# A change to a kernel

A Trainium2 kernel in raw Bass. Each change is traced through the code before it is run; then its result is given, and at the end why.

## The inputs

From the reference program:

~~~python
kernel_name = 'mk_macaron_d2_jaxref_r8_6c8524'
~~~

The reference program's inputs, by name, type and shape:

~~~text
L0_attn_x: float32 [2, 512, 512]
L0_attn_w_attn: float32 [1536, 512]
L0_attn_w_proj: float32 [512, 512]
L0_attn_adapter_wte: float32 [10, 512]
L0_attn_gating: float32 [1]
L0_ffn_W: float32 [512, 512]
L0_ffn_b: float32 [512]
L0_ffn_A: float32 [512, 32]
L0_ffn_Bmat: float32 [32, 512]
L0_ffn_LiMEs: float32 [8, 32]
L1_attn_wq: float32 [4096, 512]
L1_attn_wk: float32 [1024, 512]
L1_attn_wv: float32 [1024, 512]
L1_attn_wo: float32 [512, 4096]
L1_ffn_gate_w: float32 [16, 512]
L1_ffn_w_gate_up: float32 [16, 256, 512]
L1_ffn_w_down: float32 [16, 512, 128]
L1_ffn_shared_w_gate_up: float32 [1024, 512]
L1_ffn_shared_w_down: float32 [512, 512]
~~~

## The kernel

This version passes the check below. Parts that the changes do not touch are left out, as marked.

~~~python
from contextlib import ExitStack
import numpy as np
import concourse.bass as bass
from concourse import mybir
F32 = mybir.dt.float32
F32R = mybir.dt.float32r
BF16 = mybir.dt.bfloat16
U32 = mybir.dt.uint32
ALU = mybir.AluOpType
ACT = mybir.ActivationFunctionType
AX = mybir.AxisListType.X
RMAX = bass.bass_isa.ReduceOp.max
P = 128
B, T, C = 2, 512, 512
NT = B * T // P
TB = T // P
KC = C // P
H0, HD0, AK = 32, 16, 10
GH = P // HD0
NG0 = H0 // GH
PAIRS = GH // 2
# ... lines 22 to 38 left out
    def sb(self, name, shape, dt=F32):
        return self.ctx.enter_context(self.nc.sbuf_tensor(f"{self.name}_{name}", shape, dt))
    def ps(self, name, shape, dt=F32):
        return self.ctx.enter_context(self.nc.psum_tensor(f"{self.name}_{name}", shape, dt))
    def sem(self, name):
        Stage.used.append(self.nc.alloc_semaphore(f"{self.name}_{name}"))
        return Stage.used[-1]
def wait(eng, sem, count):
    if not (isinstance(count, int) and count <= 0):
        eng.wait_ge(sem, count)
# ... lines 49 to 57 left out
def spread(ap, shape):
    return ap.unsqueeze(len(shape) - 1).broadcast_to(shape)
# ... lines 60 to 125 left out
def lime_ffn_stage(nc, env, dram, name):
    x, xhi, xlo, ident = env["x"], env["xhi"], env["xlo"], env["ident"]
    with ExitStack() as ctx:
# ... lines 129 to 134 left out
        peak, peaks, scale = s.sb("peak", [P, 4]), s.sb("peaks", [P, 4]), s.sb("scale", [P, 2])
# ... lines 136 to 142 left out
        bank = [s.ps(f"bank{n}", [P, 512]) for n in range(8)]
# ... lines 144 to 289 left out
def moe_stage(nc, env, dram, name):
    x, xhi, xlo, ident = env["x"], env["xhi"], env["xlo"], env["ident"]
    NC = KC * 2 * MI + C
    with ExitStack() as ctx:
# ... lines 294 to 319 left out
        with nc.Block() as block:
            @block.sync
            def _(sp):
# ... lines 323 to 326 left out
                with sp.Fori(0, last_pair) as i:
                    for slot in range(2):
                        wait(sp, wlo_ready[slot], i + 1)
                        sp.dma_start(raw[slot][:, :], dram["moe_w"][bass.ds(2 * i + 2 + slot, 1), :, :].rearrange("a p n -> p (a n)")).then_inc(loaded[slot], 16)
# ... lines 331 to 361 left out
            def _(act):
                def split_hi(slot, n, downs):
                    wait(act, loaded[slot], 16 * n + 16)
                    wait(act, down_ready, downs)
                    act.activation(whi[slot][:, :], raw[slot][:, :], ACT.Copy).then_inc(whi_ready[slot], 1)
                def body(i):
                    last = isinstance(i, int) and i == last_pair
                    for j, (slot, half) in enumerate(STEPS):
# ... lines 370 to 374 left out
                        act.activation(ahi[half][:, :], prod[half][:, :], ACT.Copy).then_inc(ahi_ready, 1)
# ... lines 376 to 382 left out
            def _(pool):
                def split_lo(slot, n):
                    wait(pool, whi_ready[slot], n + 1)
                    pool.tensor_tensor(wlo[slot][:, :], raw[slot][:, :], whi[slot][:, :], ALU.subtract).then_inc(wlo_ready[slot], 1)
# ... lines 387 to 390 left out
            def _(dve):
                def body(i):
                    def add(j):
                        slot, half = STEPS[j]
                        for t in range(TB):
# ... lines 396 to 398 left out
                            dve.scalar_tensor_tensor(out=x[:, tile, :], in0=down[t][:, :],
                                                     scalar=comb[:, tile, bass.ds(2 * i + slot, 1)], in1=x[:, tile, :],
                                                     op0=ALU.mult, op1=ALU.add).then_inc(added[t], 1)
                    for j, (slot, half) in enumerate(STEPS):
# ... lines 403 to 405 left out
                        dve.tensor_tensor(prod[half][:, :], sil[half][:, :], up[half][:, :], ALU.mult).then_inc(prod_ready[half], 1)
                        wait(dve, ahi_ready, 4 * i + j + 1)
                        dve.tensor_tensor(alo[half][:, :], prod[half][:, :], ahi[half][:, :], ALU.subtract).then_inc(alo_ready, 1)
# ... lines 409 to 412 left out
def router_stage(nc, env, dram, name, comb):
    xhi, xlo, ident = env["xhi"], env["xlo"], env["ident"]
    with ExitStack() as ctx:
# ... lines 416 to 421 left out
        one, two = s.sb("one", [P, NT, E1]), s.sb("two", [P, NT, E1])
        mx, sm, rs = s.sb("mx", [P, NT]), s.sb("sm", [P, NT]), s.sb("rs", [P, NT])
        top, at, atf = s.sb("top", [P, NT, 8]), s.sb("at", [P, NT, 8], U32), s.sb("atf", [P, NT, 8])
# ... lines 425 to 430 left out
        with nc.Block() as block:
# ... lines 432 to 451 left out
            def _(act):
                act.wait_ge(loaded, 32)
                act.activation(ghi[:, :, :], gw[:, :, :], ACT.Copy).then_inc(ghi_ready, 1)
                act.wait_ge(logit_ready, 1)
                act.activation(ex[:, :, :], lg[:, :, :], ACT.Exp).then_inc(exp_ready, 1)
            @block.vector
            def _(dve):
# ... lines 459 to 466 left out
                dve.tensor_tensor(glo[:, :, :], gw[:, :, :], ghi[:, :, :], ALU.subtract).then_inc(glo_ready, 1)
# ... lines 468 to 472 left out
                dve.tensor_tensor(lg[:, :, :], lp[:, :, :], spread(mx[:, :], [P, NT, E1]), ALU.subtract).then_inc(logit_ready, 1)
# ... lines 474 to 481 left out
                for t in range(NT):
                    dve.max_index(at[:, t, :], top[:, t, :], pr[:, t, :]).then_inc(route, 1)
# ... lines 484 to 495 left out
def gqa_stage(nc, env, dram, name):
    x, xhi, xlo, ident = env["x"], env["xhi"], env["xlo"], env["ident"]
    SCALE = float(D1) ** -0.5
    NU = B * G1
    with ExitStack() as ctx:
# ... lines 501 to 528 left out
        pthi_ready, ptlo_ready, out_ready = s.sem("pthi_ready"), s.sem("ptlo_ready"), s.sem("out_ready")
        ohi_ready, olo_ready = s.sem("ohi_ready"), s.sem("olo_ready")
# ... lines 531 to 535 left out
        def final(g):
            return isinstance(g, int) and g == LAST
# ... lines 538 to 543 left out
        def out_tile(u):
            at = (u - 5) % NU
            return at // TB, at % TB
        with nc.Block() as block:
            @block.sync
            def _(sp):
                for k in ("kv", "q", "o"):
                    sp.dma_start(raw[k][:, :], dram["gqa_" + k][0]).then_inc(loaded[k], 16)
                with sp.Fori(0, LAST) as g:
                    for k in ("kv", "q", "o"):
                        wait(sp, wlo_ready[k], pieces[k] * (g + 1))
                        sp.dma_start(raw[k][:, :], dram["gqa_" + k][bass.ds(g + 1, 1), :, :].rearrange("a p n -> p (a n)")).then_inc(loaded[k], 16)
            @block.tensor
            def _(pe):
# ... lines 558 to 576 left out
                def q_part(g, u, k):
                    b, head = divmod(u, G1)
                    if k == 0:
                        wait(pe, qlo_ready, NU * g + u)
# ... lines 581 to 586 left out
                def scores(g, u, t):
                    b, n = u // G1, 4 * u + t
                    if t == 0:
                        wait(pe, qlo_ready, NU * g + u + 1)
# ... lines 591 to 602 left out
                def values(g, u):
                    b = u // G1
                    wait(pe, ptlo_ready, QT * g + 4 * u + 4)
                    wait(pe, olo_ready, NU * g + u - 1)
                    if u % G1 == 0:
                        wait(pe, vlo_ready, 2 * g + b + 1)
                    for k in range(TB):
                        last = three_passes(pe, outp[u % 2][:, :], col(vhi, b * TB + k), col(vlo, b * TB + k),
                                            pthi[:, k, :], ptlo[:, k, :], k == 0, k == TB - 1)
                    last.then_inc(out_ready, 1)
                def out_projection(g, u):
                    b, t = out_tile(u)
                    of = g if u >= 5 else g - 1
                    wait(pe, olo_ready, NU * of + G1 * (b + 1))
# ... lines 617 to 686 left out
            def _(act):
                def split_hi(k, n, piece=0):
                    wait(act, loaded[k], 16 * n + 16)
                    w = parts[k] // pieces[k]
                    act.activation(col(whi[k], piece, w), col(raw[k], piece, w), ACT.Copy).then_inc(whi_ready[k], 1)
                def q_hi(g, u):
                    wait(act, q_ready, NU * g + u + 1)
                    act.activation(qhi[u % 2][:, :], qbank[:, :], ACT.Copy, scale=SCALE).then_inc(qhi_ready, 1)
                def k_hi(n, half):
                    wait(act, k_ready, n)
                    act.activation(col(khi, half, T), sbank[:, :], ACT.Copy).then_inc(khi_ready, 1)
                def v_copy(n):
                    wait(act, v_ready, n)
                    act.activation(vt[:, :], sbank[:, :], ACT.Copy).then_inc(v_copied, 1)
                def v_hi(n, half):
                    wait(act, vt_ready, n)
                    act.activation(col(vhi, half, T), sbank[:, :], ACT.Copy).then_inc(vhi_ready, 1)
                def turned_hi(g, u, t):
                    wait(act, turned_ready, QT * g + 4 * u + t + 1)
                    act.activation(pthi[:, :, t * P:(t + 1) * P], turned[t % 2][:, :].rearrange("p (k q) -> p k q", k=TB),
                                   ACT.Copy).then_inc(pthi_ready, 1)
                def out_hi(g, u):
                    wait(act, out_ready, NU * g + u + 1)
                    act.activation(ohi[:, u, :], outp[u % 2][:, :], ACT.Copy).then_inc(ohi_ready, 1)
# ... lines 711 to 761 left out
            def _(pool):
                def split_lo(k, n, piece=0):
                    wait(pool, whi_ready[k], pieces[k] * n + piece + 1)
                    w = parts[k] // pieces[k]
                    pool.tensor_tensor(col(wlo[k], piece, w), col(raw[k], piece, w), col(whi[k], piece, w),
                                       ALU.subtract).then_inc(wlo_ready[k], 1)
                def body(g):
                    for u in range(NU):
                        for t in range(TB):
                            slot = u % 2 * TB + t
                            wait(pool, rinv_ready, QT * g + 4 * u + t + 1)
                            pool.tensor_tensor(prob[u % 2][:, t, :], prob[u % 2][:, t, :],
                                               rinv[:, slot:slot + 1].broadcast_to([P, T]), ALU.mult).then_inc(norm_ready, 1)
# ... lines 775 to 786 left out
            def _(dve):
                def q_lo(g, u):
                    wait(dve, qhi_ready, NU * g + u + 1)
                    dve.scalar_tensor_tensor(out=qlo[u % 2][:, :], in0=qbank[:, :], scalar=SCALE, in1=qhi[u % 2][:, :],
                                             op0=ALU.mult, op1=ALU.subtract).then_inc(qlo_ready, 1)
                def k_lo(n, half):
                    wait(dve, khi_ready, n)
                    dve.tensor_tensor(col(klo, half, T), sbank[:, :], col(khi, half, T), ALU.subtract).then_inc(klo_ready, 1)
                def v_lo(n, half):
                    wait(dve, vhi_ready, n)
                    dve.tensor_tensor(col(vlo, half, T), sbank[:, :], col(vhi, half, T), ALU.subtract).then_inc(vlo_ready, 1)
                def turned_lo(g, u, t):
                    wait(dve, pthi_ready, QT * g + 4 * u + t + 1)
                    dve.tensor_tensor(ptlo[:, :, t * P:(t + 1) * P], turned[t % 2][:, :].rearrange("p (k q) -> p k q", k=TB),
                                      pthi[:, :, t * P:(t + 1) * P], ALU.subtract).then_inc(ptlo_ready, 1)
                def out_lo(g, u):
                    wait(dve, ohi_ready, NU * g + u + 1)
                    dve.tensor_tensor(olo[:, u, :], outp[u % 2][:, :], ohi[:, u, :], ALU.subtract).then_inc(olo_ready, 1)
# ... lines 805 to 808 left out
                def inverse(g, u, t):
                    slot = u % 2 * TB + t
                    wait(dve, exp_ready, QT * g + 4 * u + t + 1)
                    dve.reciprocal(rinv[:, slot:slot + 1], rsum[:, slot:slot + 1]).then_inc(rinv_ready, 1)
# ... lines 813 to 853 left out
def adapter_attention_stage(nc, env, dram, name):
    with ExitStack() as ctx:
        s = Stage(nc, ctx, name)
        q, k, v = (s.sb(n, [P, NG0 * B, TB, P]) for n in "qkv")
        ak, av = s.sb("ak", [GH * AK, NG0, P]), s.sb("av", [GH * AK, NG0, P])
# ... lines 859 to 861 left out
def qkv_block(nc, env, dram, name, q, k, v, ak, av):
    xhi, xlo = env["xhi"], env["xlo"]
    with ExitStack() as ctx:
# ... lines 865 to 878 left out
        half = HD0 // 2
# ... lines 880 to 882 left out
        with nc.Block() as block:
            @block.sync
            def _(sp):
                for c in range(2):
                    sp.dma_start(raw[c][:, :, :], dram["w_attn"][:, :, c * C:(c + 1) * C]).then_inc(loaded[c], 16)
# ... lines 888 to 890 left out
                sp.dma_start(raw[0][:, :, :], dram["w_attn"][:, :, 2 * C:3 * C]).then_inc(loaded[2], 16)
            @block.tensor
            def _(pe):
                rots = plains = 0
                for c in range(3):
# ... lines 896 to 899 left out
                    for t in range(NT + (c > 0)):
# ... lines 901 to 910 left out
                        else:
                            out, ready = plain[plains % 2], plain_ready
                            out = out[0:GH * AK, :] if adapter else out[:, :]
# ... lines 914 to 921 left out
            def _(act):
                def split(c, wait):
                    act.wait_ge(loaded[c], 16)
                    wait()
                    act.activation(whi[c % 2][:, :, :], raw[c % 2][:, :, :], ACT.Copy).then_inc(whi_ready, 1)
# ... lines 927 to 929 left out
                act.activation(pre_hi[:, :, :], pre[:, :, :], ACT.Copy).then_inc(pre_hi_ready, 1)
                split(2, lambda: act.wait_ge(rot_ready, NT))
                act.wait_ge(plain_ready, 1)
                act.activation(ak[:, :, :], plain[0][0:GH * AK, :].rearrange("p (g f) -> p g f", f=P), ACT.Copy).then_inc(plain_taken, 1)
                for t in range(NT):
                    act.wait_ge(plain_ready, t + 2)
                    act.activation(place(v, t), plain[(t + 1) % 2][:, :].rearrange("p (g f) -> p g f", f=P), ACT.Copy).then_inc(plain_taken, 1)
                act.wait_ge(plain_ready, NT + 2)
                act.activation(av[:, :, :], plain[(NT + 1) % 2][0:GH * AK, :].rearrange("p (g f) -> p g f", f=P), ACT.Copy)
            @block.gpsimd
            def _(pool):
                for n in range(2 * NT):
                    dst, t = (q, k)[n // NT], n % NT
                    pool.wait_ge(turned, 3 * (n + 1))
                    pool.tensor_tensor(place(dst, t), tc[n % 2][:, :, :].rearrange("p (g h) d -> p g (h d)", g=NG0),
                                       ts[n % 2][:, :, :].rearrange("p (g h) d -> p g (h d)", g=NG0), ALU.add).then_inc(summed, 1)
            @block.vector
            def _(dve):
                def split(c):
                    dve.wait_ge(whi_ready, c + 1)
                    dve.tensor_tensor(wlo[c % 2][:, :, :], raw[c % 2][:, :, :], whi[c % 2][:, :, :], ALU.subtract).then_inc(wlo_ready, 1)
# ... lines 951 to 953 left out
                dve.tensor_tensor(pre_lo[:, :, :], pre[:, :, :], pre_hi[:, :, :], ALU.subtract).then_inc(pre_lo_ready, 1)
                for n in range(2 * NT):
                    c, t = divmod(n, NT)
                    tt, bank = t % TB, rot[n % 4][:, :].rearrange("p (h d) -> p h d", d=HD0)
                    if n == NT:
                        split(2)
                    cos = rope[:, 2 * c, tt, :].unsqueeze(1).broadcast_to([P, H0, HD0])
                    sin = rope[:, 2 * c + 1, tt, :].unsqueeze(1).broadcast_to([P, H0, HD0])
# ... lines 962 to 964 left out
                    dve.tensor_tensor(tc[n % 2][:, :, :], bank, cos, ALU.mult).then_inc(turned, 1)
                    dve.tensor_tensor(ts[n % 2][:, :, 0:half], bank[:, :, half:HD0], sin[:, :, 0:half], ALU.mult).then_inc(turned, 1)
                    dve.tensor_tensor(ts[n % 2][:, :, half:HD0], bank[:, :, 0:half], sin[:, :, half:HD0], ALU.mult).then_inc(turned, 1)
def heads_block(nc, env, dram, name, q, k, v, ak, av):
    xhi, xlo, ident = env["xhi"], env["xlo"], env["ident"]
    NU = 2 * NG0 * B
    HU = GH // 2
    SL = 4
    XROW = 3 * HD0
# ... lines 974 to 976 left out
    NAG = TB * GH
    PLACE = [0, 2, 1, 3]
    with ExitStack() as ctx:
        s = Stage(nc, ctx, name)
        qe = [s.sb(f"qe{n}", [P, TB, 2, SL, HD0], F32R) for n in range(2)]
        ke = [s.sb(f"ke{n}", [P, TB, 2, SL, HD0], F32R) for n in range(2)]
        qt, kt = (s.sb(n, [P, 8, T], F32R) for n in ("qt", "kt"))
        slab_at = [4 * sum(WIDE[:kn]) for kn in range(TB)]
        slabs = s.sb("slabs", [P, 4 * sum(WIDE)])
        vz = [s.sb(f"vz{n}", [P, TB, GH, 32]) for n in range(2)]
        akt, akt_all = s.sb("akt", [P, PAIRS, 2 * AK], F32R), s.sb("akt_all", [P, NG0, PAIRS * 2 * AK], F32R)
        avb = s.sb("avb", [GH * AK, P])
        nmx = [s.sb(f"nmx{n}", [P, 2, TB]) for n in range(2)]
        nsp = [s.sb(f"nsp{n}", [P, 2, 2, TB], F32R) for n in range(2)]
# ... lines 991 to 997 stand in the diff
        dump = [s.sb(f"dump{n}", [P, T]) for n in range(2)]
        pairmask, headmask, gating = s.sb("pairmask", [P, 2 * AK]), s.sb("headmask", [GH * AK, P]), s.sb("gating", [P, 1])
        score = [s.ps(f"score{n}", [P, 512]) for n in range(2)]
        across = [s.ps(f"across{n}", [P, 512]) for n in range(3)]
        outp, prep, misc = s.ps("outp", [P, 512]), s.ps("prep", [P, 512]), s.ps("misc", [P, 512])
        c_loaded, cleared = s.sem("c_loaded"), s.sem("cleared")
        built, turned, copied = s.sem("built"), s.sem("turned"), s.sem("copied")
        score_ready, maxed, split_ready = s.sem("score_ready"), s.sem("maxed"), s.sem("split_ready")
        shift_ready, shift_copied = s.sem("shift_ready"), s.sem("shift_copied")
        shift_loaded = [s.sem(f"shift_loaded{n}") for n in range(2)]
# ... lines 1008 to 1014 stand in the diff
        NCONST = 4
        NCLEAR = 8
        ake = slabs[0:2 * AK, 0:NG0 * GH * SL * HD0].rearrange("p (n s d) -> p n s d", s=SL, d=HD0)
        def slab(kn):
            return slabs[:, slab_at[kn]:slab_at[kn] + 4 * WIDE[kn]].rearrange("p (h w) -> p h w", h=4)
        def rows(i):
            return slice(64 * i, 64 * i + 64)
        class Turn:
            def __init__(self, n):
                self.n = n
            def unit(self, d=0):
                return self.n + d
            def pair(self, d, ab):
                return 2 * (self.n + d) + ab
            def has(self, d=0):
                return 0 <= self.n + d < NU
            def slot(self, d, ab):
                return (self.n + d) % 4 * 2 + ab
            def half(self, d=0):
                return (self.n + d) % 2
            def group(self, d=0):
                return (self.n + d) // 2
            def buf(self, d=0):
                return (self.n + d) // 2 % 2
        def pipeline(turn):
            for n in range(-3, NU + 2):
                turn(Turn(n))
        with nc.Block() as block:
            @block.sync
            def _(sp):
                for tile, src in ((maskrow[:, T - P:T], "causal"), (pairmask[:, :], "pairmask"), (headmask[:, :], "headmask"), (gating[:, :], "gating")):
                    sp.dma_start(tile, dram[src]).then_inc(c_loaded, 16)
                def shift(u, d, ab):
                    m = u.pair(d, ab)
                    wait(sp, shift_copied, m + 1)
                    wait(sp, copied, 2 * m + 2)
                    for n in range(4):
                        at = 64 * (n // 2) + XROW + n % 2
                        sp.dma_start(qt[at:at + 1, u.slot(d, ab), :].bitcast(F32),
# ... lines 1054 to 1058 left out
                pipeline(turn)
            @block.tensor
            def _(pe):
                def turn_pair(u, d, ab, which):
                    m = u.pair(d, ab)
# ... lines 1064 to 1071 stand in the diff
                def scores(u, d, ab, use):
                    m, slot = u.pair(d, ab), u.slot(d, ab)
                    r, bank = rows(use % 2), score[use % 2]
                    if use == 0:
                        wait(pe, copied, 2 * m + 2)
                    wait(pe, maxed, 8 * m + MAXED[use - 2] if use >= 2 else 8 * m - 8 + MAXED[use + 4])
                    for t in ((0, 2), (3,), (1,))[use // 2]:
                        at = P if t == 2 else 0
                        last = pe.matmul(bank[:, at:at + (t + 1) * P], qt[r, slot, t * P:(t + 1) * P], kt[r, slot, 0:(t + 1) * P], start=True, stop=True)
                    last.then_inc(score_ready, 1)
# ... lines 1082 to 1088 stand in the diff
                    if two < 2:
                        wait(pe, shift_loaded[two], 64 * (u.unit() + 1))
                    w = WIDE[kn]
                    for n in range(2):
                        wait(pe, exp_ready, 12 * u.unit() + 2 * two + n - 2)
                        if kn < 2:
                            ab = two % 2
                            pe.matmul(across[(2 * two + n) % 3][:, 0:w], kt[rows(n), u.slot(0, ab), kn * P:(kn + 1) * P],
                                      qt[rows(n), u.slot(0, ab), kn * P:T], start=True, stop=True).then_inc(across_ready, 1)
                    if kn >= 2:
                        for ab in range(2):
                            for n in range(2):
                                last = pe.matmul(across[(2 * two + n) % 3][:, ab * w:ab * w + w], kt[rows(n), u.slot(0, ab), kn * P:(kn + 1) * P],
                                                 qt[rows(n), u.slot(0, ab), kn * P:T], start=True, stop=True)
                                if ab == 1:
                                    last.then_inc(across_ready, 1)
                def values(u, d, kn):
                    wait(pe, kept, 4 * u.unit(d) + kn + 1)
                    if kn == 0:
                        wait(pe, vz_ones, 2)
                        wait(pe, vz_built, u.group(d) + 1)
                        wait(pe, ot_copied, u.unit(d))
                    for h in range(HU):
                        last = pe.matmul(outp[32 * h:32 * h + 32, kn * P:T], vz[u.buf(d)][:, kn, u.half(d) * HU + h, :], slab(kn)[:, PLACE[h], :],
# ... lines 1113 to 1140 stand in the diff
                    last.then_inc(apt_ready, 1)
                def final(u):
                    n = u.group(-3)
                    wait(pe, normed, 2 * n + 2)
                    wait(pe, apt_copied, n + 1)
                    wait(pe, avb_built, n + 1)
                    pe.matmul(misc[:, :], avb[:, :], apt[:, :], start=True, stop=False)
                    for t in range(TB):
                        last = pe.matmul(misc[:, t * P:(t + 1) * P], ytok[:, t, :], ident[:, :], start=False, stop=t == TB - 1)
                    last.then_inc(out_ready, 1)
                def turn(u):
                    for two in range(6):
                        ab, use = ((1, 2 * two) if two < 3 else (0, 2 * two - 6))
                        d = 1 if two < 3 else 2
                        if u.has(d):
                            scores(u, d, ab, use)
                        if u.has():
                            crossed(u, two)
                        if u.has(d):
                            scores(u, d, ab, use + 1)
                        if two == 0:
                            if u.has(2):
# ... lines 1163 to 1195 stand in the diff
                                        ident[0:2 * AK, 0:2 * AK])
                last.then_inc(aket_ready, 1)
                wait(pe, akt_ready, 1)
                wait(pe, cleared, NCLEAR)
                pipeline(turn)
            @block.scalar
            def _(act):
                def turned_copy(u, d, ab, which):
                    m = u.pair(d, ab)
                    wait(act, turned, 2 * m + which + 1)
                    act.activation((qt, kt)[which][:, u.slot(d, ab), :], prep[:, :], ACT.Copy).then_inc(copied, 1)
                def shift_copy(u, ab):
                    m = u.pair(1, ab)
                    wait(act, shift_ready, m + 1)
                    wait(act, shift_loaded[ab], 64 * u.unit(1))
                    act.activation(xrow[ab][:, :], prep[0:16, 0:P], ACT.Copy, scale=-1.0).then_inc(shift_copied, 1)
                def exps(u, two):
                    kn = 0 if two < 2 else 1 if two < 4 else two - 2
                    wait(act, pv_done, 4 * u.unit(-1) + kn + 1)
                    w = WIDE[kn]
                    for n in range(2):
                        use = 2 * two + n
                        wait(act, across_ready, 12 * u.unit() + use + 1)
                        if kn < 2:
                            dst, src = slab(kn)[:, 2 * n + two % 2, :], across[use % 3][:, 0:w]
                        else:
                            dst, src = slab(kn)[:, 2 * n:2 * n + 2, :], across[use % 3][:, 0:2 * w].rearrange("p (h w) -> p h w", h=2)
                        act.activation(dst, src, ACT.Exp).then_inc(exp_ready, 1)
                def out_copy(u):
                    wait(act, pv_done, 4 * u.unit(-1) + 4)
                    wait(act, token_ready, u.unit(-1))
                    act.activation(ot[:, :], outp[:, :], ACT.Copy).then_inc(ot_copied, 1)
                def turn(u):
# ... lines 1229 to 1264 stand in the diff
                    act.activation(ake[:, :, slot, :].bitcast(F32R), src, ACT.Copy).then_inc(ake_step, 1)
                wait(act, akt_ready, 1)
                pipeline(turn)
            @block.gpsimd
            def _(pool):
                def expand(u, d, ab, which):
                    m, n = u.pair(d, ab), u.group(d)
                    h = (u.half(d) * HU + 2 * ab) * HD0
                    src = (q, k)[which][:, bass.ds(n, 1), :, h:h + 2 * HD0].rearrange("p a t (h d) -> p (a t) h d", d=HD0)
                    dst = (qe, ke)[which][ab]
                    wait(pool, turned, 2 * m - 3 + which)
                    for slot in ((0, 2), (0, 1))[which]:
                        pool.tensor_copy(dst[:, :, :, slot, :], src).then_inc(built, 1)
                    wait(pool, built, 6 * m + 3 * which + 1)
                    pool.tensor_tensor(dst[:, :, :, 1 + which, :], src, dst[:, :, :, 0, :].bitcast(F32), ALU.subtract).then_inc(built, 1)
                def split(u, ab):
# ... lines 1281 to 1285 left out
                    pool.tensor_tensor(nsp[ab][:, :, 1, :], nmx[ab][:, :, :], nsp[ab][:, :, 0, :].bitcast(F32), ALU.subtract).then_inc(split_ready, 1)
                def keep(u, d, kn):
                    wait(pool, exp_ready, 12 * u.unit(d) + ENDS[kn])
                    at = slab(kn)[:, :, 0:P]
                    pool.affine_select(at, at, [[0, 4], [1, P]], ALU.is_ge, 0.0, base=0, channel_multiplier=-1).then_inc(kept, 1)
                def value_tiles(u):
                    n = u.group(1)
                    wait(pool, pv_done, 8 * n - 8)
                    wait(pool, vz_ones, 2)
                    pool.tensor_copy(vz[u.buf(1)][:, :, :, 0:HD0], v[:, bass.ds(n, 1), :, :].rearrange("p a t (h d) -> p (a t) h d", d=HD0)).then_inc(vz_built, 1)
                def turn(u):
                    if u.has(-1):
                        keep(u, -1, 3)
                    if u.has(1):
                        split(u, 0)
                    if u.has(2):
                        expand(u, 2, 1, 0)
# ... lines 1303 to 1311 stand in the diff
                        split(u, 1)
                    if u.has(3):
                        expand(u, 3, 0, 0)
                    if u.has():
                        keep(u, 0, 1)
                    if u.has(3):
                        expand(u, 3, 0, 1)
                    if u.has():
                        keep(u, 0, 2)
                    if u.half() and u.has(1):
                        value_tiles(u)
# ... lines 1323 to 1332 stand in the diff
                for a in ke:
                    pool.memset(a[:, :, :, 3, 0:2].bitcast(F32), 1.0).then_inc(cleared, 1)
                for a in ke:
                    pool.memset(a[:, :, :, 3, 2:HD0].bitcast(F32), 0.0).then_inc(cleared, 1)
                pool.memset(ake[:, :, 3, :], 0.0).then_inc(cleared, 1)
                pool.memset(maskrow[:, 0:T - P], 0.0).then_inc(cleared, 1)
                for a in vz:
# ... lines 1340 to 1345 stand in the diff
                def maxes(u, d, ab, use):
                    m = u.pair(d, ab)
                    if use == 0:
                        wait(dve, split_ready, 2 * m - 2)
                    wait(dve, score_ready, 6 * m + use + 1)
                    for n, t in enumerate(((0, 2), (3,), (1,))[use // 2]):
                        at, w = P if t == 2 else 0, (t + 1) * P
                        done = 8 * m + (MAXED[use - 1] if use else 0) + n
                        wait(dve, maxed, done - 1)
# ... lines 1355 to 1387 stand in the diff
                        d = 1 if two < 3 else 2
# ... lines 1389 to 1408 stand in the diff
                dve.tensor_tensor(akt_all[:, :, :].rearrange("p g (a n) -> p (g a) n", n=2 * AK),
                                  misc[:, 0:NG0 * PAIRS * 2 * AK].rearrange("p (a n) -> p a n", n=2 * AK),
                                  pairmask[:, :].unsqueeze(1).broadcast_to([P, NG0 * PAIRS, 2 * AK]), ALU.mult).then_inc(akt_ready, 1)
                pipeline(turn)
def projection_block(nc, env, dram, name):
    x, xhi, xlo = env["x"], env["xhi"], env["xlo"]
    with ExitStack() as ctx:
        s = Stage(nc, ctx, name)
        raw, whi, wlo = s.sb("raw", [P, KC, C]), s.sb("whi", [P, KC, C], F32R), s.sb("wlo", [P, KC, C], F32R)
        bank = [s.ps(f"bank{n}", [P, C]) for n in range(4)]
        loaded, whi_ready, wlo_ready, out_ready, added = (s.sem(n) for n in ("loaded", "whi_ready", "wlo_ready", "out_ready", "added"))
        with nc.Block() as block:
# ... lines 1421 to 1424 left out
            def _(act):
                act.wait_ge(loaded, 16)
                act.activation(whi[:, :, :], raw[:, :, :], ACT.Copy).then_inc(whi_ready, 1)
            @block.tensor
            def _(pe):
                pe.wait_ge(wlo_ready, 1)
                for t in range(NT):
                    if t >= 4:
                        pe.wait_ge(added, t - 3)
                    tok = slice(t * P, (t + 1) * P)
# ... lines 1435 to 1437 left out
                    last.then_inc(out_ready, 1)
            @block.vector
            def _(dve):
                dve.wait_ge(whi_ready, 1)
                dve.tensor_tensor(wlo[:, :, :], raw[:, :, :], whi[:, :, :], ALU.subtract).then_inc(wlo_ready, 1)
                for t in range(NT):
                    dve.wait_ge(out_ready, t + 1)
# ... lines 1445 to 1454 left out
def macaron_kernel(nc, dram, out, stages=None):
    with ExitStack() as ctx:
        s = Stage(nc, ctx, "all")
        env = {"x": s.sb("x", [P, NT, C]), "ident": s.sb("ident", [P, P]),
# ... lines 1459 to 1468 left out
def constants():
    f = np.float32
    causal = np.where(np.arange(P)[None, :] <= np.arange(P)[:, None], f(0), f(-3e38)).astype(f)
    theta = (f(1) / f(10000.0) ** (np.arange(0, HD0, 2, dtype=f) / f(HD0))).astype(f)
    angle = np.outer(np.arange(T, dtype=f), theta).astype(f)
    angle = np.concatenate([angle, angle], 1).astype(np.float64)
    sign = np.where(np.arange(HD0) < HD0 // 2, -1.0, 1.0)
    cos, sin = np.cos(angle), np.sin(angle) * sign
    rope = np.stack([cos * 0.25, sin * 0.25, cos, sin]).astype(f).reshape(4, TB, P, HD0).transpose(2, 0, 1, 3)
    rows = np.arange(P)[:, None]
    return {
# ... lines 1480 to 1485 left out
        "pairmask": (rows // 64 == np.arange(2 * AK)[None, :] // AK).astype(f),
        "headmask": (np.arange(GH * AK)[:, None] // AK == np.arange(P)[None, :] // HD0).astype(f),
# ... lines 1488 to 1523 left out
~~~

## The check

Each version is built for the chip and then run in the instruction-level simulator with its race detector on. The run must end, and the outputs must be finite and agree with the reference within bounds. A version can fail by a data race, a semaphore race, a deadlock, NaN or inf, wrong values, a read of memory that it has not written, or a refusal by the build. The simulator fills memory that was never written with NaN and refuses most reads of bytes that still belong to an earlier tile.

## Change 1, to the kernel above

~~~diff
--- before.py
+++ after.py
@@ -991,7 +991,8 @@
         xrow = [s.sb(f"xrow{n}", [16, P], F32R) for n in range(2)]
         ot, ytok = s.sb("ot", [P, T]), s.sb("ytok", [P, TB, P])
         rinv = s.sb("rinv", [P, TB * HU])
-        amax, asum, ainv, ginv = (s.sb(n, [P, NAG]) for n in ("amax", "asum", "ainv", "ginv"))
+        amax, asum, ainv = (s.sb(n, [P, NAG]) for n in ("amax", "asum", "ainv"))
+        gatemask = s.sb("gatemask", [GH * AK, P])
         asub, aprob = (s.sb(n, [P, NAG, AK]) for n in ("asub", "aprob"))
         apt = s.sb("apt", [GH * AK, T])
         maskrow = s.sb("maskrow", [P, T])
@@ -1008,7 +1009,8 @@
         across_ready, exp_ready, kept, pv_done = s.sem("across_ready"), s.sem("exp_ready"), s.sem("kept"), s.sem("pv_done")
         vz_ones, vz_built, ot_copied, token_ready, inverted, normed = (s.sem(n) for n in ("vz_ones", "vz_built", "ot_copied", "token_ready", "inverted", "normed"))
         ake_step, aket_ready, akt_ready, akt_built, avb_built = (s.sem(n) for n in ("ake_step", "aket_ready", "akt_ready", "akt_built", "avb_built"))
-        ascore_ready, astep, asub_ready, aexp_ready, ginv_ready = (s.sem(n) for n in ("ascore_ready", "astep", "asub_ready", "aexp_ready", "ginv_ready"))
+        ascore_ready, astep, asub_ready, aexp_ready, inverse_ready = (s.sem(n) for n in ("ascore_ready", "astep", "asub_ready", "aexp_ready", "inverse_ready"))
+        gated = s.sem("gated")
         aprob_ready, apt_ready, apt_copied = s.sem("aprob_ready"), s.sem("apt_ready"), s.sem("apt_copied")
         out_ready, ohi_ready, olo_ready = s.sem("out_ready"), s.sem("ohi_ready"), s.sem("olo_ready")
         xh, xl = (a[:, :, :].rearrange("p k n -> p (k n)") for a in (xhi, xlo))
@@ -1064,8 +1066,8 @@
                     src = (qe, ke)[which][ab]
                     wait(pe, built, 6 * m + 3 + 3 * which)
                     wait(pe, copied, 2 * m + which)
-                    if which == 1:
-                        wait(pe, shift_copied, m - 1)
+                    if which == 0:
+                        wait(pe, shift_copied, m - 2)
                     for t in range(TB):
                         last = pe.transpose(prep[:, t * P:(t + 1) * P], src[:, t, :, :, :].rearrange("p h s d -> p (h s d)").bitcast(F32), ident[:, :])
                     last.then_inc(turned, 1)
@@ -1082,7 +1084,7 @@
                 def shift_turn(u, ab):
                     m = u.pair(1, ab)
                     wait(pe, split_ready, 2 * m + 2)
-                    wait(pe, copied, 2 * m + 5 if u.has(2) else 4 * NU)
+                    wait(pe, copied, 2 * m + 6 if u.has(2) else 4 * NU)
                     pe.transpose(prep[0:16, 0:P], nsp[ab][:, :, :, :].rearrange("p i s t -> p (i s t)").bitcast(F32), ident[:, :]).then_inc(shift_ready, 1)
                 def crossed(u, two):
                     kn = 0 if two < 2 else 1 if two < 4 else two - 2
@@ -1113,28 +1115,37 @@
                                          start=kn == 0, stop=kn == TB - 1)
                     last.then_inc(pv_done, 1)
                 def tokens(u):
-                    wait(pe, ot_copied, u.unit(-1) + 1)
-                    if u.half(-1):
-                        wait(pe, apt_copied, u.group(-1) + 1)
+                    n = u.unit(-2)
+                    wait(pe, ot_copied, n + 1)
+                    if u.half():
+                        wait(pe, asub_ready, min((n + 3) // 2, NG0 * B))
+                        wait(pe, apt_copied, (n + 1) // 2)
                     else:
-                        wait(pe, asub_ready, u.group(-1) + 1)
+                        wait(pe, ohi_ready, n // 2)
+                        wait(pe, olo_ready, n // 2)
+                    wait(pe, normed, n)
                     for t in range(TB):
                         last = pe.transpose(misc[:, t * P:(t + 1) * P], ot[:, t * P:(t + 1) * P], ident[:, :])
                     last.then_inc(token_ready, 1)
                 def adapter_scores(u):
                     n = u.group()
                     wait(pe, akt_built, n + 1)
-                    wait(pe, ohi_ready, n)
-                    wait(pe, olo_ready, n)
-                    for t in range(TB):
-                        for p in range(PAIRS):
-                            at = t * GH * AK + p * 2 * AK
-                            last = pe.matmul(misc[:, at:at + 2 * AK], qt[:, u.slot(p // 2 - 1, p % 2), t * P:(t + 1) * P], akt[:, p, :], start=True, stop=True)
-                    last.then_inc(ascore_ready, 1)
+                    wait(pe, apt_copied, n)
+                    wait(pe, normed, 2 * n - 1)
+                    for i in range(2):
+                        r = slice(64 * i, 64 * i + XROW)
+                        wait(pe, ascore_ready, 2 * n + i)
+                        for t in range(TB):
+                            for p in range(PAIRS):
+                                at = (t * GH + 2 * p + i) * AK
+                                last = pe.matmul(misc[:, at:at + AK], qt[r, u.slot(p // 2, p % 2), t * P:(t + 1) * P], akt[r, p, i * AK:(i + 1) * AK],
+                                                 start=True, stop=True)
+                        last.then_inc(ascore_ready, 1)
                 def adapter_turn(u):
                     n = u.group(-2)
                     wait(pe, aprob_ready, n + 1)
                     wait(pe, normed, 2 * n + 1)
+                    wait(pe, asub_ready, n + 1)
                     for t in range(TB):
                         last = pe.transpose(misc[0:GH * AK, t * P:(t + 1) * P],
                                             aprob[:, t * GH:(t + 1) * GH, :].rearrange("p h k -> p (h k)"), ident[:, :])
@@ -1163,33 +1174,34 @@
                                 turn_pair(u, 2, 0, 0)
                             if u.has(-1):
                                 values(u, -1, 2)
-                            if u.half() and u.has(-3):
-                                final(u)
+                            if u.has(-2):
+                                tokens(u)
                         if two == 1:
-                            if u.has(1):
-                                shift_turn(u, 0)
+                            if u.has(2):
+                                turn_pair(u, 2, 0, 1)
                             if u.has(-1):
                                 values(u, -1, 3)
-                            if u.has(2):
-                                turn_pair(u, 2, 0, 1)
-                            if not u.half() and u.has(-2):
-                                adapter_turn(u)
-                        if two == 2 and u.half() and u.has():
-                            adapter_scores(u)
+                        if two == 2 and u.has(1):
+                            shift_turn(u, 0)
                         if two == 3:
                             if u.has(2):
                                 turn_pair(u, 2, 1, 0)
                             if u.has():
                                 values(u, 0, 0)
+                            if not u.half() and u.has(-2):
+                                adapter_turn(u)
+                            if u.half() and u.has(-3):
+                                final(u)
                         if two == 4:
+                            if u.has(2):
+                                turn_pair(u, 2, 1, 1)
+                            if not u.half() and u.has():
+                                adapter_scores(u)
+                        if two == 5:
                             if u.has(1):
                                 shift_turn(u, 1)
-                            if u.has(-1):
-                                tokens(u)
-                            if u.has(2):
-                                turn_pair(u, 2, 1, 1)
-                        if two == 5 and u.has():
-                            values(u, 0, 1)
+                            if u.has():
+                                values(u, 0, 1)
                 wait(pe, ake_step, 4)
                 for n in range(NG0 * PAIRS):
                     last = pe.transpose(misc[:, n * 2 * AK:(n + 1) * 2 * AK], ake[:, 2 * n:2 * n + 2, :, :].rearrange("p n s d -> p (n s d)"),
@@ -1229,36 +1241,36 @@
                     for two in range(6):
                         if u.has():
                             exps(u, two)
-                        if two == 0 and u.has(2):
-                            turned_copy(u, 2, 0, 0)
-                        if two == 1:
-                            if u.half() and u.has(-3):
-                                n = u.group(-3)
-                                wait(act, out_ready, n + 1)
-                                act.activation(xh[:, bass.ds(n * T, T)], misc[:, :], ACT.Copy).then_inc(ohi_ready, 1)
-                            if u.has(1):
-                                shift_copy(u, 0)
+                        if two == 0:
                             if u.has(2):
-                                turned_copy(u, 2, 0, 1)
+                                turned_copy(u, 2, 0, 0)
+                            if u.half() and u.has():
+                                n = u.group()
+                                wait(act, asub_ready, n + 1)
+                                act.activation(asub[:, :, :], asub[:, :, :], ACT.Exp, scale=float(HD0 ** 0.5 / C ** 0.5)).then_inc(aexp_ready, 1)
+                        if two == 1 and u.has(2):
+                            turned_copy(u, 2, 0, 1)
                         if two == 2:
                             if u.has(-1):
                                 out_copy(u)
+                            if u.has(1):
+                                shift_copy(u, 0)
+                        if two == 3:
+                            if u.has(2):
+                                turned_copy(u, 2, 1, 0)
                             if not u.half() and u.has(-2):
                                 n = u.group(-2)
                                 wait(act, apt_ready, n + 1)
                                 wait(act, out_ready, n)
                                 act.activation(apt[:, :], misc[0:GH * AK, :], ACT.Copy).then_inc(apt_copied, 1)
-                        if two == 3 and u.has(2):
-                            turned_copy(u, 2, 1, 0)
-                        if two == 4:
-                            if u.has(1):
-                                shift_copy(u, 1)
-                            if u.has(2):
-                                turned_copy(u, 2, 1, 1)
-                            if u.half() and u.has():
-                                n = u.group()
-                                wait(act, asub_ready, n + 1)
-                                act.activation(asub[:, :, :], asub[:, :, :], ACT.Exp, scale=float(HD0 ** 0.5 / C ** 0.5)).then_inc(aexp_ready, 1)
+                            if u.half() and u.has(-3):
+                                n = u.group(-3)
+                                wait(act, out_ready, n + 1)
+                                act.activation(xh[:, bass.ds(n * T, T)], misc[:, :], ACT.Copy).then_inc(ohi_ready, 1)
+                        if two == 4 and u.has(2):
+                            turned_copy(u, 2, 1, 1)
+                        if two == 5 and u.has(1):
+                            shift_copy(u, 1)
                 src = ak[0:2 * AK, :, :].rearrange("p g (h d) -> p (g h) d", d=HD0)
                 wait(act, cleared, NCLEAR)
                 for slot in (0, 1):
@@ -1303,9 +1315,9 @@
                         expand(u, 2, 1, 1)
                     if not u.half() and u.has(-2):
                         n = u.group(-2)
-                        wait(pool, ginv_ready, n + 1)
+                        wait(pool, inverse_ready, n + 1)
                         wait(pool, apt_ready, n)
-                        pool.tensor_tensor(aprob[:, :, :], asub[:, :, :], spread(ginv[:, :], [P, NAG, AK]), ALU.mult).then_inc(aprob_ready, 1)
+                        pool.tensor_tensor(aprob[:, :, :], asub[:, :, :], spread(ainv[:, :], [P, NAG, AK]), ALU.mult).then_inc(aprob_ready, 1)
                     if u.has():
                         keep(u, 0, 0)
                     if u.has(1):
@@ -1323,10 +1335,10 @@
                     if u.half() and u.has():
                         n = u.group()
                         wait(pool, out_ready, n)
-                        pool.tensor_tensor(avb[:, :], av[:, bass.ds(n // B, 1), :].rearrange("p a f -> p (a f)"), headmask[:, :], ALU.mult).then_inc(avb_built, 1)
+                        pool.tensor_tensor(avb[:, :], av[:, bass.ds(n // B, 1), :].rearrange("p a f -> p (a f)"), gatemask[:, :], ALU.mult).then_inc(avb_built, 1)
                     if not u.half() and u.has():
                         n = u.group()
-                        wait(pool, ascore_ready, n)
+                        wait(pool, ascore_ready, 2 * n)
                         pool.tensor_copy(akt[:, :, :].rearrange("p a n -> p (a n)"), akt_all[:, bass.ds(n // B, 1), :].rearrange("p a n -> p (a n)")).then_inc(akt_built, 1)
                 for a in qe:
                     pool.memset(a[:, :, :, 3, :].bitcast(F32), 0.0).then_inc(cleared, 1)
@@ -1340,6 +1352,7 @@
                     pool.memset(a[:, :, :, HD0:32], 1.0).then_inc(vz_ones, 1)
                 wait(pool, c_loaded, 16 * NCONST)
                 wait(pool, akt_ready, 1)
+                wait(pool, gated, 1)
                 pipeline(turn)
             @block.vector
             def _(dve):
@@ -1355,33 +1368,31 @@
                         dve.tensor_tensor_reduce(dump[done % 2][:, 0:w], score[use % 2][:, at:at + w], maskrow[:, T - w:T], 1.0, -3e38, ALU.add, ALU.max,
                                                  nmx[ab][:, use % 2, t:t + 1]).then_inc(maxed, 1)
                 def norm(u):
-                    U = u.unit(-1)
+                    n, half = u.unit(-2), u.half()
                     grp = misc[:, :].rearrange("p (n c) -> p n c", c=32)
-                    wait(dve, token_ready, U + 1)
+                    wait(dve, token_ready, n + 1)
                     dve.reciprocal(rinv[:, :], grp[:, :, HD0]).then_inc(inverted, 1)
-                    wait(dve, inverted, U + 1)
-                    if not u.half(-1):
-                        wait(dve, out_ready, u.group(-1))
-                    dst = ytok[:, :, u.half(-1) * 64:u.half(-1) * 64 + 64].rearrange("p t (h d) -> p t h d", d=HD0)
+                    wait(dve, inverted, n + 1)
+                    if not half:
+                        wait(dve, out_ready, n // 2)
+                    dst = ytok[:, :, half * 64:half * 64 + 64].rearrange("p t (h d) -> p t h d", d=HD0)
                     dve.tensor_tensor(dst, grp[:, :, 0:HD0].rearrange("p (t h) d -> p t h d", h=HU),
                                       rinv[:, :].rearrange("p (t h) -> p t h", h=HU).unsqueeze(3).broadcast_to([P, TB, HU, HD0]), ALU.mult).then_inc(normed, 1)
                 def adapter_softmax(u):
                     n = u.group()
                     grp = misc[:, 0:NAG * AK].rearrange("p (n k) -> p n k", k=AK)
-                    wait(dve, ascore_ready, n + 1)
+                    wait(dve, ascore_ready, 2 * n + 2)
                     dve.tensor_reduce(amax[:, :], grp, AX, ALU.max).then_inc(astep, 1)
-                    wait(dve, astep, 3 * n + 1)
+                    wait(dve, astep, 2 * n + 1)
                     wait(dve, aprob_ready, n)
                     dve.tensor_tensor(asub[:, :, :], grp, spread(amax[:, :], [P, NAG, AK]), ALU.subtract).then_inc(asub_ready, 1)
                 def adapter_inverse(u):
                     n = u.group()
                     wait(dve, aexp_ready, n + 1)
                     dve.tensor_reduce(asum[:, :], asub[:, :, :], AX, ALU.add).then_inc(astep, 1)
-                    wait(dve, astep, 3 * n + 2)
-                    dve.reciprocal(ainv[:, :], asum[:, :]).then_inc(astep, 1)
-                    wait(dve, astep, 3 * n + 3)
+                    wait(dve, astep, 2 * n + 2)
                     wait(dve, aprob_ready, n)
-                    dve.tensor_scalar(ginv[:, :], ainv[:, :], gating[:, 0:1], None, ALU.mult).then_inc(ginv_ready, 1)
+                    dve.reciprocal(ainv[:, :], asum[:, :]).then_inc(inverse_ready, 1)
                 def turn(u):
                     for two in range(6):
                         ab, use = ((1, 2 * two) if two < 3 else (0, 2 * two - 6))
@@ -1389,20 +1400,21 @@
                         if u.has(d):
                             maxes(u, d, ab, use)
                             maxes(u, d, ab, use + 1)
-                        if two == 1 and u.half() and u.has(-3):
-                            n = u.group(-3)
-                            wait(dve, out_ready, n + 1)
-                            wait(dve, ohi_ready, n + 1)
-                            dve.tensor_tensor(xl[:, bass.ds(n * T, T)], misc[:, :], xh[:, bass.ds(n * T, T)], ALU.subtract).then_inc(olo_ready, 1)
-                        if two == 3 and u.half() and u.has():
-                            adapter_softmax(u)
+                        if two == 2 and u.has(-2):
+                            norm(u)
+                        if two == 4 and u.half() and u.has():
+                            adapter_inverse(u)
                         if two == 5:
-                            if u.has(-1):
-                                norm(u)
-                            if u.half() and u.has():
-                                adapter_inverse(u)
+                            if not u.half() and u.has():
+                                adapter_softmax(u)
+                            if u.half() and u.has(-3):
+                                n = u.group(-3)
+                                wait(dve, out_ready, n + 1)
+                                wait(dve, ohi_ready, n + 1)
+                                dve.tensor_tensor(xl[:, bass.ds(n * T, T)], misc[:, :], xh[:, bass.ds(n * T, T)], ALU.subtract).then_inc(olo_ready, 1)
                 src = ak[0:2 * AK, :, :].rearrange("p g (h d) -> p (g h) d", d=HD0)
                 wait(dve, c_loaded, 16 * NCONST)
+                dve.tensor_scalar(gatemask[:, :], headmask[:, :], gating[0:GH * AK, 0:1], None, ALU.mult).then_inc(gated, 1)
                 wait(dve, ake_step, 2)
                 dve.tensor_tensor(ake[:, :, 2, :].bitcast(F32R), src, ake[:, :, 0, :], ALU.subtract).then_inc(ake_step, 2)
                 wait(dve, aket_ready, 1)
~~~

### Trace

1. The hunks in order.
- SBUF: `ginv` leaves, `gatemask` [80, 128] enters.
- Semaphores: `ginv_ready` becomes `inverse_ready`, `gated` is added.
- `turn_pair`: the `shift_copied` wait moves to `which == 0` with m-2. `shift_turn`: `copied` 2m+6. Both guard `prep`.
- `tokens`: now unit(-2), with new waits before it writes `misc`.
- `adapter_scores`: two row halves of 48 rows, run on even turns. `adapter_turn`: one extra wait.
- PE, ACT and DVE turn schedules are reordered.
- Pool: `ainv`, `gatemask`, `ascore_ready` 2n, and a wait on `gated`.
- DVE: `norm`, softmax and inverse are renumbered, and `gatemask` is computed.

2. Constants. GH = 8, NG0 = 4, NU = 16, NAG = 32. `pipeline` is a Python loop over n = -3..17, so `min(...)` acts on ints. SBUF grows by 512 - 128 = 384 bytes per partition, which is small.

3. Is `prep` guarded in the new order? PE per turn: pair(2,0) q, k, shift 0, pair(2,1) q, k, shift 1. ACT copies in the same order.
- `turn_pair(u,2,0,0)`: m = 2u+4, waits `shift_copied` 2u+2, which is last turn's pair 2u+1.
- `turn_pair(u,2,1,0)`: waits 2u+3, which is this turn's pair 2u+2.
- `shift_turn(u,0)`: m = 2u+2, waits `copied` 4u+10, which pair 2u+4 k gives.
- `shift_turn(u,1)`: waits 4u+12, which pair 2u+5 k gives.
- First trips: u = -2 has m = 0 and waits nothing; u = -1 waits 0, then 1. Each count matches.

4. At u = 14 no `turn_pair` separates the two shifts, and `copied` is just 64. Does `shift_turn(u,1)` overwrite `prep` under `shift_copy(u,0)`? PE first ran `crossed(u,5)`, which waits `exp_ready` up to 12u+9. That is an ACTIVATE of `exps(u,4)`, queued behind the two == 2 copy. The Trainium skill's PSUM page calls the ScalarE queue strict FIFO, and back-to-back ACTIVATEs overlap only briefly; several lie between. This closes.

5. `misc` on even turn u = 2g: tokens(unit 2g-2), norm, `adapter_turn(g-1)`, apt copy, `adapter_scores(g)`, softmax(g). On odd turn 2g+1: tokens(unit 2g-1), norm, `final(g-1)`, xh copy, xl subtract.
- Even tokens wait ohi and olo = g, which cover groups 0..g-1.
- Odd tokens wait `asub_ready` g+1 and `apt_copied` g.
- `adapter_turn` waits `normed` 2g-1, the count after unit 2g-2.
- `adapter_scores` waits `apt_copied` g.
- `final` waits `normed` 2g.
- u = 17: min(9, 8) = 8 softmaxes exist, and `apt_copied` 8 comes from turn 16.

6. The first tokens run at u = 2 and carry no `asub_ready` wait beyond ohi/olo 0. Can they overwrite `misc` while softmax(0) reads it? ACT waited `asub_ready` 1 at turn 1, two == 0, before later copies there. PE waited for those through `copied` in turn 1, two 3 and 4. A semaphore chain therefore exists.

7. Values of `adapter_scores`. `r` covers rows 0..47 or 64..111. The columns `i * AK` are the block that `pairmask` keeps for rows // 64 == i, and slot 3 of `ake`, rows 48..63 of each half, is memset to 0.0, so the dropped products were zeros. Output offset (8t+2p+i)*10 equals the old 80t+20p+10i. Pairs use units u and u+1 on an even u, which is the same group. Unit u+1 was copied in turn u-1, and PE has waited for it. Shift DMAs write partitions 48, 49, 112 and 113, outside the new rows, so loading pair(1,1) cannot collide. Reuse of slot u comes in turn u+2 behind `turned`.

8. Are two row tiles writing one bank at once? The PSUM page says TensorE writes from different row tiles of one tiling mode into one bank and quadrant at once raise a collision. The line `wait(pe, ascore_ready, 2 * n + i)` makes i = 1 wait for the last i = 0 matmul. Before i = 0 the previous `misc` writes have been waited for: `apt_copied` n, or `akt_ready` for n = 0. After i = 1, tokens wait for softmax. Starts at 0 and 64 are legal, and dtypes remain F32R on both sides.

9. Adapter chain. `astep` is 2n before softmax(n), 2n+1 after its reduce, 2n+2 after the sum. `asub` is overwritten after `aprob_ready` n. `ainv` has the same wait. The `asum` overwrite comes after softmax waited `aprob_ready`, which needed `inverse_ready`. ACT exp at turn 2n+1 precedes DVE inverse at two == 4. Pool uses `ainv` in turn 2n+2.

10. `norm`: tokens wait `normed` n, so `rinv` is free. `ytok` half 0 waits `out_ready` n//2 = k for unit 2k, and final(k-1) ran in turn 2k+1. `ot`: `out_copy` in turn u waits `token_ready` u-1, given at two == 0. Tokens need `ot_copied` u-1 from the previous turn.

11. Deadlock at PE two == 4? `adapter_scores` waits `akt_built` n+1, which Pool gives at the end of its turn after `keep(u,0,2)`. That needs exps through two == 4. `crossed(u,4)` was issued already, and ACT's two == 3 apt copy needs PE two == 3 only. `expand(u,3,0,1)` waits `turned` 4u+10, given at two == 1. No cycle. On odd turns Pool's avb waits `out_ready` n from final at two == 3, whose inputs come earlier: `normed` from DVE two == 2, `avb_built` from turn 2n-1.

12. DVE two == 2 norm needs tokens at two == 0, and from DVE the PE scores through two == 2 need only earlier maxes. ACT's `out_copy` precedes its `shift_copy`, and PE `values(u,0,0)` waits it at two == 3. SP's turn order and the start of `split` are left out; shifts merely come one step later, so the counts there remain reachable by the next turn.

13. `gatemask`: DVE writes it after `c_loaded` 64, with a [80,1] F32 scalar. Pool waits `gated` 1 before the pipeline. Formerly `gating` multiplied token rows, so if its source is one replicated value, scaling 80 adapter rows gives the same product. The source line is left out, but `gating` was applied per token partition while tokens and heads had to share it.

14. Forecast: no fault found. The riskiest access is the split score matmul in one bank, closed by `wait(pe, ascore_ready, 2 * n + i)`. Next is the u = 2 token transpose, closed through ACT's `asub_ready` wait. The version is expected to pass.

Verdict before the run: it passes the check (chance of passing: 86 in 100).

### Result

The version passed the check. It also gave the right result on a Trainium2 chip.

## Why change 1 passed

A near version failed with a data race:

~~~text
PsumBankConflict: PSUM bank conflict (core 0): PE WRITE(st1b_misc) and the earlier DVE READ(st1b_misc) both use PSUM bank 7, partitions 0-31, and nothing orders them: the earlier instruction is DVE instruction #415 and engine PE is only synchronized with DVE instructions through #414.
Prior Instruction I-5659 : DVE TensorTensor wait:S[st1b_ohi_ready]>=1 out=[dt.float32r@all_xlo_set:[[4096, 128], [1, 512]]] in=[dt.float32@st1b_misc_set:[[512, 128], [1, 512]], dt.float32r@all_xhi_set:[[4096, 128], [1, 512]]] op=AluOpType.subtract  update:S[st1b_olo_ready]++1
[cut]
~~~

From that version to this one:

~~~diff
--- before.py
+++ after.py
@@ -1119,8 +1119,9 @@
                     wait(pe, ot_copied, n + 1)
                     if u.half():
-                        wait(pe, asub_ready, (n + 3) // 2)
+                        wait(pe, asub_ready, min((n + 3) // 2, NG0 * B))
+                        wait(pe, apt_copied, (n + 1) // 2)
                     else:
-                        wait(pe, ohi_ready, (n - 1) // 2)
-                        wait(pe, olo_ready, (n - 1) // 2)
+                        wait(pe, ohi_ready, n // 2)
+                        wait(pe, olo_ready, n // 2)
                     wait(pe, normed, n)
                     for t in range(TB):
~~~

The narrowest place is the token transpose into `misc` on even turns. `final(u)` runs on odd turns u for group (u-3)//2, and DVE subtracts from `misc` into `xl` at two == 5. The next PE writer is `tokens` at two == 0 of the following turn.

At turn 4, n = 2. The subtract of turn 3, group 0, raises `olo_ready` to 1. This version has `wait(pe, olo_ready, n // 2)`, which is 1. The near version had `(n - 1) // 2`, which is 0, so nothing held PE back. The message fits: the DVE subtract waiting `ohi_ready` >= 1 is the group 0 one, and PE was synchronized only through #414. The PE instruction is not named; it is likely the turn 4 transpose.

The `ohi_ready` count changes in the same way. The `min` and the added `apt_copied` wait serve the tail. At u = 17, n = 15, the near `asub_ready` wait asks for 9 while only 8 softmaxes exist; that would likely hang, not run. With no `adapter_scores` at u = 16, `wait(pe, apt_copied, (n + 1) // 2)`, here 8, holds PE behind the last apt copy.

The deciding rule is from the message and the PSUM page: accesses of two engines to one bank and quadrant must be ordered. The page adds that the chip raises an error rather than stalling.

The trace in hindsight. Step 5 decided it, by naming the even-turn wait, but its count is false: "Even tokens wait ohi and olo = g, which cover groups 0..g-1". At u = 2g, n = 2g-2, so the wait is g-1 and covers groups 0..g-2. That suffices, since turn 2g-1 ran `final` for group g-2. Step 6 used the right value, 0, at u = 2.

Step 5's numbers for u = 17 are right and match the near diff's other lines. Step 12 leaves SP's turn order unseen, and step 13 rests on the left-out `gating` source; the pass settles both for this test. Step 11 rests on `ENDS`, also left out. Steps 3, 4 and 8 recount correctly.

To carry over. When a change moves users of a shared PSUM bank to other turns, find for each writer the last reader before it and compute the wait count at an early turn and at the tail, where some stages no longer run.
